# Rescheduling the row sums, the diagonal copies and the scaled-feature step of the normalised-adjacency kernel across ScalarE, VectorE and GpSimd

A Trainium2 kernel in raw Bass, reviewed for correctness before it was run.

## The reference

~~~python
import numpy as np
import jax
import jax.numpy as jnp
def _softmax(x, axis=-1):
    return jax.nn.softmax(x, axis=axis)
def _gelu(x):
    return jax.nn.gelu(x, approximate=True)
def _silu(x):
    return jax.nn.silu(x)
def _sigmoid(x):
    return jax.nn.sigmoid(x)
def _layernorm(x, axis=-1, eps=1e-05):
    m = jnp.mean(x, axis=axis, keepdims=True)
    v = jnp.var(x, axis=axis, keepdims=True)
    return (x - m) / jnp.sqrt(v + eps)
def _scatter_add(tgt, idx, src, axis=0):
    return tgt.at[idx].add(src)
def _segment_sum(src, seg, n):
    return jax.ops.segment_sum(src, seg, n)
kernel_name = 'mk_adj_preln_d1_adj_r2_1dba7e'
def setup_inputs(seed: int=0):
    np.random.seed(seed)
    _w = jnp.asarray
    def _rec_inputs():
        import jax
        import jax.numpy as jnp
        _gk = jax.random.key(seed)
        x = -0.0002928 + 1 * jax.random.normal(jax.random.fold_in(_gk, 1), (4096, 256), jnp.float32)
        _a = jax.random.bernoulli(jax.random.fold_in(_gk, 2), 0.000488281, (4096, 4096))
        _a = jnp.logical_or(_a, jnp.swapaxes(_a, -1, -2))
        _a = jnp.logical_or(_a, jnp.eye(4096, dtype=bool))
        _af = _a.astype(jnp.float32)
        _af = _af * jax.random.uniform(jax.random.fold_in(_gk, 3), (4096, 4096), jnp.float32, 0.05, 1)
        adj = _af
        return (x, adj)
    x, adj = _rec_inputs()
    def _L0_gnn_setup():
        import jax, jax.numpy as jnp
        import numpy as np
        N = 4096
        DIN = 256
        DOUT = 256
        key = jax.random.key(seed)
        k1, k2, k3 = jax.random.split(key, 3)
        x = jax.random.normal(k1, (N, DIN), dtype=jnp.float32)
        adj = jax.random.uniform(k2, (N, N), dtype=jnp.float32)
        W = jax.random.normal(k3, (DIN, DOUT), dtype=jnp.float32) * (1.0 / np.sqrt(DIN))
        b = jnp.zeros((DOUT,), dtype=jnp.float32)
        return {'x': x, 'adj': adj, 'W': W, 'b': b}
    _L0_gnn_all = _L0_gnn_setup()
    _L0_gnn_in = {k: v for k, v in _L0_gnn_all.items() if k in ('W', 'b')}
    del _L0_gnn_all
    return {'x': x, 'adj': adj, 'L0_gnn_W': _L0_gnn_in['W'], 'L0_gnn_b': _L0_gnn_in['b']}
def reference(x, adj, L0_gnn_W, L0_gnn_b):
    import jax
    import jax.numpy as jnp
    def _L0_gnn_ref(x, adj, W, b):
        import jax, jax.numpy as jnp
        import numpy as np
        N = 4096
        DIN = 256
        DOUT = 256
        rowsum = adj.sum(axis=1)
        d_inv_sqrt = jnp.where(rowsum > 0, rowsum ** (-0.5), 0.0)
        normalized_adj = d_inv_sqrt[:, None] * adj * d_inv_sqrt[None, :]
        support = normalized_adj @ x
        out = support @ W + b
        return jax.nn.relu(out)
    h = jnp.maximum(_layernorm(x, axis=-1), 0.0)
    x = x + _L0_gnn_ref(h, adj, L0_gnn_W, L0_gnn_b)
    return x
_drawn_inputs = setup_inputs
def setup_inputs(seed=0):
    import zlib
    import numpy as np
    out = dict(_drawn_inputs(seed))
    spreads = {'L0_gnn_b': (0.0, 0.1)}
    factors = {}
    for name, (base, spread) in spreads.items():
        noise = np.random.default_rng([zlib.crc32(name.encode()), seed]).standard_normal(out[name].shape)
        drawn = base * np.exp(spread * noise) if base else spread * noise
        out[name] = jnp.asarray(drawn.astype(out[name].dtype))
    for name, factor in factors.items():
        out[name] = (out[name] * factor).astype(out[name].dtype)
    return out
~~~

## The kernel before

This version passed the check below.

~~~python
from contextlib import ExitStack
import numpy as np
import concourse.bass as bass
from concourse import mybir
ALU = mybir.AluOpType
ACT = mybir.ActivationFunctionType
AX = mybir.AxisListType
F32 = mybir.dt.float32
BF16 = mybir.dt.bfloat16
F32R = mybir.dt.float32r
P = 128
QN = 4
R = 32
BANK = 512
DMA = 16
EPS = 1e-5
TINY = float(np.finfo(np.float32).tiny)
def at_least(eng, sem, value):
    if not isinstance(value, int) or value > 0:
        eng.wait_ge(sem, value)
def build(nc, x, adj, w, b, out):
    N, D = x.shape
    SPAN = N // QN
    NT = SPAN // R
    TG = 4
    NS = NT // TG
    GW = TG * R
    KD = D // P
    XP = 4
    XT = NT // XP
    AR = 4
    RING = 4
    SUMMED = 5
    FIRST_TAKES = 12
    QA = QN - 1
    SPLIT = 1
    BUSY = 4
    LAG = 2
    adj_rows = adj.rearrange("(q t r) c -> t r q c", q=QN, r=R)
    x_rows = x.rearrange("(q t r) f -> q r t f", q=QN, r=R)
    out_rows = out.rearrange("(q t r) f -> t q r f", q=QN, r=R)
    def left_groups(T):
        return TG * (T * (T - 1) // 2 + T)
    def left_end(n):
        T, s = divmod(n, TG)
        return left_groups(T) + (s + 1) * T
    def right_groups(T):
        return left_groups(NS) + TG * sum(NS - 1 - u for u in range(T + 1, NS - 1))
    def place(k):
        return (NS - 1 - k // TG) * TG + k % TG
    def group_end(k):
        W, s = divmod(k, TG)
        return left_groups(NS) - TG + s + 1 if W == 0 else right_groups(NS - 1 - W) + (s + 1) * W
    def finished(groups):
        return sum(group_end(k) + LAG <= groups for k in range(NT)) if groups > left_groups(NS) else 0
    loads = []
    for T in reversed(range(NS - 1)):
        rows = 4 if NS - 1 - T <= 2 else 2 if NS - 1 - T <= 4 else 1
        loads += [(T, s, rows) for s in range(0, TG, rows)]
    def load_end(u):
        T, s, rows = loads[u]
        return right_groups(T) + (s + rows) * (NS - 1 - T)
    with ExitStack() as ctx:
        def sb(name, shape, dt=F32):
            return ctx.enter_context(nc.sbuf_tensor(name, shape, dt))
        def ps(name, shape):
            return ctx.enter_context(nc.psum_tensor(name, shape, F32))
        def sem(name):
            return ctx.enter_context(nc.semaphore(name))
        w_sb = sb("w_sb", [P, KD, D])
        b_sb = sb("b_sb", [P, D])
        ident = sb("ident", [P, P])
        same_r = sb("same_r", [P, P])
        own_q = sb("own_q", [P, QN])
        minus_half = sb("minus_half", [P, XT])
        stats = sb("stats", [P, NT, 6])
        mean2 = sb("mean2", [P, XT])
        mean_dif = sb("mean_dif", [P, XT])
        mean_dif2 = sb("mean_dif2", [P, XT])
        m2 = sb("m2", [P, XT])
        m2_eps = sb("m2_eps", [P, XT])
        mean = sb("mean", [P, NT])
        var = sb("var", [P, NT])
        rstd = sb("rstd", [P, NT])
        natural = [sb(f"natural{s}", [P, QN, SPAN]) for s in range(TG)]
        diag = [sb(f"diag{s}", [P, QN, GW]) for s in range(TG)]
        at = [sb(f"at{k}", [P, TG, P]) for k in range(RING)]
        hi = [sb(f"hi{k}", [P, TG, P], F32R) for k in range(RING)]
        lo = [sb(f"lo{k}", [P, TG, P], F32R) for k in range(RING)]
        part_sum = sb("part_sum", [P, NT, QN])
        own_part = sb("own_part", [P, QN])
        row_sum = sb("row_sum", [P, 1])
        row_safe = [sb(f"row_safe{e}", [P, 1]) for e in range(2)]
        row_pos = [sb(f"row_pos{e}", [P, 1]) for e in range(2)]
        row_pow = sb("row_pow", [P, 1])
        d = sb("d", [P, NT])
        G = sb("G", [P, NT, 2, D], F32R)
        acc = sb("acc", [P, NT, D])
        x_again = sb("x_again", [P, TG, D])
        result = [sb(f"result{s}", [P, D]) for s in range(TG)]
        def half(k, i):
            return at[k][:, 2 * i:2 * i + 2, :].rearrange("p t r -> p (t r)")
        centred = [half(j // 2, j % 2) for j in range(AR)]
        hT = [half(2 + j // 2, j % 2) for j in range(AR)]
        hi_total, total = w_sb[:, 0, :], w_sb[:, 1, :]
        junk = [x_again[:, 2 * i:2 * i + 2, :].rearrange("p s f -> p (s f)").bitcast(BF16) for i in range(2)]
        bank = ps("bank", [P, TG, BANK])
        ps_hT = [ps(f"ps_hT{j}", [P, BANK]) for j in range(AR)]
        ps_sum = ps_hT[0:2]
        x_landed = [sem(f"x_landed{c}") for c in range(XP)]
        x_again_landed = [sem(f"x_again_landed{s}") for s in range(TG)]
        w_landed = sem("w_landed")
        b_landed = sem("b_landed")
        consts_made = sem("consts_made")
        stats_step = sem("stats_step")
        mean_ready = sem("mean_ready")
        var_ready = sem("var_ready")
        rstd_ready = sem("rstd_ready")
        centred_ready = sem("centred_ready")
        hT_made = sem("hT_made")
        hT_ready = sem("hT_ready")
        hw_made = sem("hw_made")
        hw_ready = sem("hw_ready")
        natural_landed = [sem(f"natural_landed{s}") for s in range(TG)]
        quarter_summed = sem("quarter_summed")
        last_summed = sem("last_summed")
        diag_copied = sem("diag_copied")
        sum_made = sem("sum_made")
        own_summed = sem("own_summed")
        sum_ready = sem("sum_ready")
        pow_done = sem("pow_done")
        d_ready = sem("d_ready")
        G_ready = sem("G_ready")
        at_ready = sem("at_ready")
        hi_ready = sem("hi_ready")
        lo_ready = sem("lo_ready")
        lo_ready2 = sem("lo_ready2")
        group_used = sem("group_used")
        G_hi_made = sem("G_hi_made")
        acc_saved = sem("acc_saved")
        hi_totalled = sem("hi_totalled")
        bank_taken = sem("bank_taken")
        biased_ready = sem("biased_ready")
        result_ready = sem("result_ready")
        stored = [sem(f"stored{s}") for s in range(TG)]
        pool_step = sem("pool_step")
        block = ctx.enter_context(nc.Block())
        def rows_of(eng, groups):
            if groups and 2 * groups % RING == 0:
                with eng.Fori(0, 2) as h:
                    for e in range(2):
                        yield 2 * h + e, e * groups
            else:
                for s in range(TG):
                    yield s, s * groups
        def right_part(slot, i, T):
            width = (NS - 1 - T) * GW
            flat = natural[slot][:, :, :].rearrange("p q c -> p (q c)")
            return flat[:, i * QN * width:(i + 1) * QN * width].rearrange("p (q c) -> p q c", q=QN)
        @block.sync
        def _(sp):
            for c in range(XP):
                for q in range(QN):
                    sp.dma_start(acc[q * R:(q + 1) * R, c * XT:(c + 1) * XT, :],
                                 x_rows[q, :, c * XT:(c + 1) * XT, :]).then_inc(x_landed[c], DMA)
                if c == 0:
                    sp.dma_start(w_sb[:, :, :], w.rearrange("(k p) n -> p k n", p=P)).then_inc(w_landed, DMA)
            for n in range(NT):
                s = n % TG
                if n >= TG:
                    sp.wait_ge(quarter_summed, QA * (n - TG + 1))
                    sp.wait_ge(last_summed, QA * (n - TG + 1))
                    sp.wait_ge(diag_copied, n - TG + 1)
                    if n >= 2 * TG:
                        sp.wait_ge(at_ready, left_end(n - TG))
                for q in range(QN):
                    sp.dma_start(natural[s][q * R:(q + 1) * R, :, :],
                                 adj_rows[n, :, :, q * SPAN:(q + 1) * SPAN]).then_inc(natural_landed[s], DMA)
            sp.dma_start(b_sb[:, :], b.partition_broadcast(P)).then_inc(b_landed, DMA)
            def load_right(u):
                T, s, rows = loads[u]
                for i in range(rows):
                    for q in range(QN):
                        sp.dma_start(right_part(u % TG, i, T)[q * R:(q + 1) * R],
                                     adj_rows[TG * T + s + i, :, :, q * SPAN + GW * (T + 1):(q + 1) * SPAN]
                                     ).then_inc(natural_landed[u % TG], DMA)
            def load_x(k):
                for q in range(QN):
                    sp.dma_start(x_again[q * R:(q + 1) * R, k % TG, :], x_rows[q, :, place(k), :]).then_inc(
                        x_again_landed[k % TG], DMA)
            def store(k):
                sp.wait_ge(result_ready, k + 1)
                for q in range(QN):
                    sp.dma_start(out_rows[place(k), q], result[k % TG][q * R:(q + 1) * R, :]).then_inc(
                        stored[k % TG], DMA)
                if k + TG < NT:
                    load_x(k + TG)
            k = 0
            for u in range(len(loads)):
                free = left_end(NT - TG + u) if u < TG else load_end(u - TG)
                for k in range(k, finished(free - 1)):
                    store(k)
                k = finished(free - 1)
                if u < TG:
                    sp.wait_ge(quarter_summed, QA * (NT - TG + u + 1))
                    sp.wait_ge(last_summed, QA * (NT - TG + u + 1))
                    sp.wait_ge(diag_copied, NT - TG + u + 1)
                sp.wait_ge(at_ready, free)
                load_right(u)
                if u == 1:
                    sp.wait_ge(quarter_summed, QA * NT)
                    for f in range(TG):
                        load_x(f)
            for k in range(k, NT):
                store(k)
            for s in range(TG):
                sp.wait_ge(stored[s], QN * DMA * (NT // TG))
        @block.scalar
        def _(act):
            def sum_quarter(n, q):
                if q == 0:
                    act.wait_ge(natural_landed[n % TG], QN * DMA * (n // TG + 1))
                if q == 0:
                    at_least(act, quarter_summed, QA * n)
                elif q == 1:
                    at_least(act, last_summed, QA * min(n, SUMMED))
                else:
                    act.wait_ge(quarter_summed, QA * n + q - 1)
                nc.scalar.activation(junk[q % 2], natural[n % TG][:, q, :], ACT.Copy,
                                     accum_out=part_sum[:, n, q:q + 1]).then_inc(
                                         *((quarter_summed, 1) if q < QA else (last_summed, QA)))
            def take_hw(t):
                if t % XT == 0:
                    act.wait_ge(rstd_ready, t // XT + 1)
                act.wait_ge(hw_made, t + 1)
                nc.scalar.activation(acc[:, t, :], bank[:, t % AR, 0:D], ACT.Copy,
                                     scale=rstd[:, t:t + 1]).then_inc(hw_ready, 1)
            def round_group(k):
                act.wait_ge(at_ready, k + 1)
                at_least(act, group_used, k - RING + 1)
                nc.scalar.copy(hi[k % RING][:, :, :], at[k % RING][:, :, :]).then_inc(hi_ready, 1)
            for t in range(FIRST_TAKES):
                take_hw(t)
            for n in range(SUMMED):
                for q in range(QN):
                    take_hw(FIRST_TAKES + QN * n + q)
                    sum_quarter(n, q)
            k = 0
            for n in range(NT):
                T, s = divmod(n, TG)
                quarters = list(range(QA)) if SUMMED <= n + 1 < NT else []
                for g in range(T):
                    round_group(k)
                    k += 1
                    if T >= BUSY and quarters:
                        sum_quarter(n + 1, quarters.pop(0))
                if s == TG - 1:
                    for j in range(TG):
                        round_group(k)
                        k += 1
                for q in quarters:
                    sum_quarter(n + 1, q)
            for k in range(k, right_groups(-1)):
                round_group(k)
        @block.gpsimd
        def _(pool):
            step = [0]
            def then(ins):
                step[0] += 1
                ins.then_inc(pool_step, 1)
                pool.wait_ge(pool_step, step[0])
            then(nc.gpsimd.memset(minus_half[:, :], -0.5))
            then(nc.gpsimd.memset(ident[:, :], 0.0))
            then(nc.gpsimd.memset(same_r[:, :], 0.0))
            then(nc.gpsimd.memset(own_q[:, :], 0.0))
            then(nc.gpsimd.affine_select(out=ident[:, :], in_=ident[:, :], compare_op=ALU.not_equal, fill=1.0,
                                         base=0, pattern=[[-1, P]], channel_multiplier=1))
            for q in range(QN):
                v = same_r[:, :].rearrange("p (a r) -> p a r", a=QN)
                then(nc.gpsimd.affine_select(out=v, in_=v, compare_op=ALU.not_equal, fill=1.0,
                                             base=-q * R, pattern=[[0, QN], [-1, R]], channel_multiplier=1))
                then(nc.gpsimd.memset(own_q[q * R:(q + 1) * R, q:q + 1], 1.0))
            pool.sem_inc(consts_made, 1)
            for c in range(XP):
                pool.wait_ge(var_ready, c + 1)
                nc.gpsimd.tensor_tensor(out=rstd[:, c * XT:(c + 1) * XT], in0=var[:, c * XT:(c + 1) * XT],
                                        in1=minus_half[:, :], op=ALU.pow).then_inc(rstd_ready, 1)
            def subtract(k, slot):
                pool.wait_ge(hi_ready, k + 1)
                at_least(pool, group_used, k - RING + 1)
                nc.gpsimd.tensor_tensor(out=lo[slot][:, SPLIT:, :], in0=at[slot][:, SPLIT:, :],
                                        in1=hi[slot][:, SPLIT:, :].bitcast(F32),
                                        op=ALU.subtract).then_inc(lo_ready2, 1)
            for s in range(TG):
                pool.wait_ge(natural_landed[s], QN * DMA)
                nc.gpsimd.tensor_copy(diag[s][:, :, :], natural[s][:, :, 0:GW]).then_inc(diag_copied, 1)
            for T in range(NS):
                for i, (s, j0) in enumerate(rows_of(pool, T)):
                    n = TG * T + s
                    for g in range(max(T, 1)):
                        if g < T:
                            subtract(left_groups(T) + s * T + g, (j0 + g) % RING)
                        if g == min(1, max(T - 1, 0)):
                            pool.wait_ge(sum_ready, n + 1)
                            nc.gpsimd.tensor_tensor(out=row_pow[:, :], in0=row_safe[i % 2][:, :],
                                                    in1=minus_half[:, 0:1], op=ALU.pow).then_inc(pow_done, 1)
                            pool.wait_ge(pow_done, n + 1)
                            nc.gpsimd.tensor_tensor(out=d[:, bass.ds(n, 1)], in0=row_pow[:, :],
                                                    in1=row_pos[i % 2][:, :], op=ALU.mult).then_inc(d_ready, 1)
                for j in range(TG):
                    subtract(left_groups(T) + TG * T + j, j)
            for T in reversed(range(NS - 1)):
                W = NS - 1 - T
                for s, j0 in rows_of(pool, W):
                    for g in range(W):
                        subtract(right_groups(T) + s * W + g, (j0 + g) % RING)
        @block.vector
        def _(dve):
            def moments(c):
                tiles = slice(c * XT, (c + 1) * XT)
                before = c * (XT + 2)
                dve.wait_ge(x_landed[c], QN * DMA)
                for t in range(c * XT, (c + 1) * XT):
                    nc.vector.bn_stats(stats[:, t, :], acc[:, t, :]).then_inc(stats_step, 1)
                dve.wait_ge(stats_step, before + XT)
                st = stats[:, tiles, :]
                nc.vector.tensor_tensor(out=mean2[:, :], in0=st[:, :, 1], in1=st[:, :, 4], op=ALU.add)
                nc.vector.tensor_tensor(out=mean_dif[:, :], in0=st[:, :, 1], in1=st[:, :, 4], op=ALU.subtract)
                nc.vector.tensor_tensor(out=m2[:, :], in0=st[:, :, 2], in1=st[:, :, 5],
                                        op=ALU.add).then_inc(stats_step, 1)
                dve.wait_ge(stats_step, before + XT + 1)
                nc.vector.tensor_scalar(mean[:, tiles], mean2[:, :], 0.5, None, ALU.mult).then_inc(mean_ready, 1)
                nc.vector.tensor_tensor(out=mean_dif2[:, :], in0=mean_dif[:, :], in1=mean_dif[:, :], op=ALU.mult)
                nc.vector.tensor_scalar(m2_eps[:, :], m2[:, :], 1.0 / D, EPS, ALU.mult,
                                        ALU.add).then_inc(stats_step, 1)
                dve.wait_ge(stats_step, before + XT + 2)
                nc.vector.scalar_tensor_tensor(out=var[:, tiles], in0=mean_dif2[:, :], scalar=0.25,
                                               in1=m2_eps[:, :], op0=ALU.mult, op1=ALU.add).then_inc(var_ready, 1)
            def centre(i):
                for j in range(AR):
                    t = AR * i + j
                    at_least(dve, hT_made, t - AR + 1)
                    nc.vector.tensor_scalar(centred[j], acc[:, t, :], mean[:, bass.ds(t, 1)],
                                            0.0, ALU.subtract, ALU.max).then_inc(centred_ready, 1)
            def move_hT(i):
                for j in range(AR):
                    t = AR * i + j
                    dve.wait_ge(hT_made, t + 1)
                    at_least(dve, hw_made, t - AR + 1)
                    nc.vector.tensor_copy(hT[j], ps_hT[j][:, 0:D]).then_inc(hT_ready, 1)
            moments(0)
            dve.wait_ge(mean_ready, 1)
            centre(0)
            centre(1)
            move_hT(0)
            for c in range(1, XP):
                moments(c)
                dve.wait_ge(mean_ready, c + 1)
                with dve.Fori(c * XT // AR, (c + 1) * XT // AR) as i:
                    centre(i)
                    move_hT(i - 1)
            move_hT(NT // AR - 1)
            def subtract(k):
                slot = k % RING
                dve.wait_ge(hi_ready, k + 1)
                at_least(dve, group_used, k - RING + 1)
                nc.vector.tensor_tensor(out=lo[slot][:, 0:SPLIT, :], in0=at[slot][:, 0:SPLIT, :],
                                        in1=hi[slot][:, 0:SPLIT, :].bitcast(F32),
                                        op=ALU.subtract).then_inc(lo_ready, 1)
            def move(k, src):
                at_least(dve, lo_ready, k - RING + 1)
                at_least(dve, lo_ready2, k - RING + 1)
                nc.vector.transpose(at[k % RING][:, :, :].rearrange("p t (q r) -> p q t r", q=QN),
                                    src.rearrange("p q (t c) -> p q t c", c=R)).then_inc(at_ready, 1)
            def row_sums(n):
                dve.wait_ge(sum_made, n + 1)
                nc.vector.tensor_tensor_reduce(
                    out=own_part[:, :], in0=ps_sum[n % 2][:, 0:QN], in1=own_q[:, :], scale=1.0,
                    scalar=0.0, op0=ALU.mult, op1=ALU.add,
                    accum_out=row_sum[:, :]).then_inc(own_summed, 1)
                dve.wait_ge(own_summed, n + 1)
                at_least(dve, d_ready, n - 1)
                nc.vector.tensor_scalar(row_safe[n % 2][:, :], row_sum[:, :], TINY, None, ALU.max)
                nc.vector.tensor_scalar(row_pos[n % 2][:, :], row_sum[:, :], 0.0, None,
                                        ALU.is_gt).then_inc(sum_ready, 1)
            dve.wait_ge(consts_made, 1)
            dve.wait_ge(hw_ready, NT)
            dve.wait_ge(diag_copied, TG)
            dve.wait_ge(last_summed, QA * SUMMED)
            k = 0
            for n in range(NT):
                T, s = divmod(n, TG)
                if n >= TG:
                    dve.wait_ge(natural_landed[s], QN * DMA * (T + 1))
                    at_least(dve, at_ready, left_groups(T - 1) + TG * (T - 1) + s + 1)
                    nc.vector.tensor_copy(diag[s][:, :, :],
                                          natural[s][:, :, T * GW:(T + 1) * GW]).then_inc(diag_copied, 1)
                if n >= SUMMED:
                    nc.vector.tensor_reduce(out=part_sum[:, n, QA:QN], in_=natural[s][:, QA, :], op=ALU.add,
                                            axis=AX.X).then_inc(last_summed, QA)
                if T >= 1:
                    dve.wait_ge(group_used, left_groups(T) - TG + s + 1)
                    nc.vector.tensor_copy(hi_total, bank[:, s, 0:D]).then_inc(hi_totalled, 1)
                    dve.wait_ge(hi_totalled, n - TG + 1)
                    nc.vector.tensor_tensor(out=acc[:, n - TG, :], in0=hi_total, in1=bank[:, s, D:2 * D],
                                            op=ALU.add).then_inc(acc_saved, 1)
                if T == 0:
                    row_sums(n)
                for g in range(T):
                    move(k, natural[s][:, :, g * GW:(g + 1) * GW])
                    if g > 0 or s > 0 and T >= BUSY:
                        subtract(k - 1)
                    k += 1
                    if g == min(1, T - 1):
                        row_sums(n)
                if 0 < T < BUSY or T and s == TG - 1:
                    subtract(k - 1)
                dve.wait_ge(d_ready, n + 1)
                nc.vector.tensor_scalar(G[:, n, 0, :], acc[:, n, :], d[:, n:n + 1], None,
                                        ALU.mult).then_inc(G_hi_made, 1)
                dve.wait_ge(G_hi_made, n + 1)
                nc.vector.scalar_tensor_tensor(
                    out=G[:, n, 1, :], in0=acc[:, n, :], scalar=d[:, n:n + 1],
                    in1=G[:, n, 0, :].bitcast(F32), op0=ALU.mult, op1=ALU.subtract).then_inc(G_ready, 1)
                if s == TG - 1:
                    for j in range(TG):
                        move(k, diag[j][:, :, :])
                        if j > 0:
                            subtract(k - 1)
                        k += 1
                    subtract(k - 1)
            def finish(k):
                t, s = place(k), k % TG
                dve.wait_ge(group_used, group_end(k))
                if k < TG:
                    nc.vector.tensor_copy(hi_total, bank[:, s, 0:D]).then_inc(hi_totalled, 1)
                else:
                    nc.vector.tensor_tensor(out=hi_total, in0=bank[:, s, 0:D], in1=acc[:, t, :],
                                            op=ALU.add).then_inc(hi_totalled, 1)
                dve.wait_ge(hi_totalled, NT - TG + k + 1)
                nc.vector.tensor_tensor(out=total, in0=bank[:, s, D:2 * D], in1=hi_total,
                                        op=ALU.add).then_inc(bank_taken, 1)
                dve.wait_ge(bank_taken, k + 1)
                at_least(dve, stored[s], QN * DMA * (k // TG))
                nc.vector.scalar_tensor_tensor(out=result[s][:, :], in0=total, scalar=d[:, t:t + 1],
                                               in1=b_sb[:, :], op0=ALU.mult, op1=ALU.add).then_inc(biased_ready, 1)
                dve.wait_ge(biased_ready, k + 1)
                dve.wait_ge(x_again_landed[s], QN * DMA * (k // TG + 1))
                nc.vector.scalar_tensor_tensor(out=result[s][:, :], in0=result[s][:, :], scalar=0.0,
                                               in1=x_again[:, s, :], op0=ALU.max, op1=ALU.add).then_inc(result_ready, 1)
            dve.wait_ge(acc_saved, NT - TG)
            dve.wait_ge(b_landed, DMA)
            landed = [NT // TG] * TG
            for u, (T, s0, rows) in enumerate(loads):
                slot = u % TG
                landed[slot] += rows
                dve.wait_ge(natural_landed[slot], QN * DMA * landed[slot])
                for i in range(rows):
                    for g in range(NS - 1 - T):
                        move(k, right_part(slot, i, T)[:, :, g * GW:(g + 1) * GW])
                        if k > left_groups(NS):
                            subtract(k - 1)
                        k += 1
                        for f in range(finished(k - 1), finished(k)):
                            finish(f)
            subtract(k - 1)
            for f in range(finished(k), NT):
                finish(f)
        @block.tensor
        def _(pe):
            def transpose_rows(i):
                for j in range(AR):
                    t = AR * i + j
                    pe.wait_ge(centred_ready, t + 1)
                    at_least(pe, hT_ready, t - AR + 1)
                    for f in range(KD):
                        last = nc.tensor.transpose(ps_hT[j][:, f * P:(f + 1) * P], centred[j][:, f * P:(f + 1) * P],
                                                   ident[:, :])
                    last.then_inc(hT_made, 1)
            def project(i):
                for j in range(AR):
                    t = AR * i + j
                    pe.wait_ge(hT_ready, t + 1)
                    at_least(pe, hw_ready, t - AR + 1)
                    for f in range(KD):
                        last = nc.tensor.matmul(bank[:, j, 0:D], hT[j][:, f * P:(f + 1) * P], w_sb[:, f, :],
                                                start=(f == 0), stop=(f == KD - 1))
                    last.then_inc(hw_made, 1)
            pe.wait_ge(consts_made, 1)
            pe.wait_ge(w_landed, DMA)
            transpose_rows(0)
            transpose_rows(1)
            project(0)
            with pe.Fori(1, NT // AR - 1) as i:
                transpose_rows(i + 1)
                project(i)
            project(NT // AR - 1)
            def multiply(k, slot, s, g, first, last):
                pe.wait_ge(hi_ready, k + 1)
                for j in range(TG):
                    nc.tensor.matmul(bank[:, s, :], hi[slot][:, j, :],
                                     G[:, g * TG + j, :, :].rearrange("p a f -> p (a f)"),
                                     start=(first and j == 0), stop=False)
                pe.wait_ge(lo_ready, k + 1)
                for j in range(TG):
                    if j == SPLIT:
                        pe.wait_ge(lo_ready2, k + 1)
                    mm = nc.tensor.matmul(bank[:, s, D:2 * D], lo[slot][:, j, :], G[:, g * TG + j, 0, :],
                                          start=False, stop=(last and j == TG - 1))
                mm.then_inc(group_used, 1)
            pe.wait_ge(hw_ready, NT)
            pe.wait_ge(hT_ready, NT)
            for T in range(NS):
                for i, (s, j0) in enumerate(rows_of(pe, T)):
                    n = TG * T + s
                    pe.wait_ge(quarter_summed, QA * (n + 1))
                    pe.wait_ge(last_summed, QA * (n + 1))
                    at_least(pe, own_summed, n - 1)
                    nc.tensor.matmul(ps_sum[i % 2][:, 0:QN], same_r[:, :], part_sum[:, n, :],
                                     start=True, stop=True).then_inc(sum_made, 1)
                    if T >= 1:
                        pe.wait_ge(acc_saved, n - TG + 1)
                    for g in range(T):
                        multiply(left_groups(T) + s * T + g, (j0 + g) % RING, s, g, g == 0, False)
                pe.wait_ge(G_ready, TG * (T + 1))
                for s in range(TG):
                    multiply(left_groups(T) + TG * T + s, s, s, T, T == 0, True)
            for T in reversed(range(NS - 1)):
                W = NS - 1 - T
                for s, j0 in rows_of(pe, W):
                    pe.wait_ge(bank_taken, TG * (W - 1) + s + 1)
                    for g in range(W):
                        multiply(right_groups(T) + s * W + g, (j0 + g) % RING, s, T + 1 + g, g == 0, g == W - 1)
INPUTS = ["x", "adj", "L0_gnn_W", "L0_gnn_b"]
def kernel(**inputs):
    import concourse.bacc as bacc
    from concourse.bass_utils import run_bass_kernel_spmd
    nc = bacc.Bacc("TRN2", target_bir_lowering=False, num_devices=1)
    arrays, args = {}, []
    for name in INPUTS:
        a = np.ascontiguousarray(inputs[name])
        arrays[f"in_{name}"] = a
        args.append(nc.dram_tensor(f"in_{name}", a.shape, mybir.dt.from_np(a.dtype), kind="ExternalInput").ap())
    out = nc.dram_tensor("out", arrays["in_x"].shape, F32, kind="ExternalOutput").ap()
    build(nc, *args, out)
    r = run_bass_kernel_spmd(nc, [arrays], core_ids=[0])
    return r.results[0]["out"]
~~~

## The change

The change rebalances the row-sum work and takes waits off VectorE's critical path. ScalarE now sums all four quarters only for the first three rows, and VectorE sums the last quarter of every later row, from row 4 on one row ahead of its use. The first four rows become a software-pipelined prelude in which `make_G(n - 1)` runs behind `row_sums(n)`. In the main loop the diagonal copies also move one row ahead, and the degree computation moves from the second to the fourth group of a row, so its inputs should be ready when they are needed.

~~~diff
--- before.py
+++ after.py
@@ -30,12 +30,14 @@
     XT = NT // XP
     AR = 4
     RING = 4
     SUMMED = 5
-    FIRST_TAKES = 12
+    WHOLE = 3
     QA = QN - 1
+    FIRST_TAKES = 6
     SPLIT = 1
     BUSY = 4
+    D_AT = 3
     LAG = 2
     adj_rows = adj.rearrange("(q t r) c -> t r q c", q=QN, r=R)
     x_rows = x.rearrange("(q t r) f -> q r t f", q=QN, r=R)
     out_rows = out.rearrange("(q t r) f -> t q r f", q=QN, r=R)
@@ -222,9 +224,9 @@
                     act.wait_ge(natural_landed[n % TG], QN * DMA * (n // TG + 1))
                 if q == 0:
                     at_least(act, quarter_summed, QA * n)
                 elif q == 1:
-                    at_least(act, last_summed, QA * min(n, SUMMED))
+                    at_least(act, last_summed, QA * min(n, WHOLE))
                 else:
                     act.wait_ge(quarter_summed, QA * n + q - 1)
                 nc.scalar.activation(junk[q % 2], natural[n % TG][:, q, :], ACT.Copy,
                                      accum_out=part_sum[:, n, q:q + 1]).then_inc(
@@ -240,12 +242,16 @@
                 at_least(act, group_used, k - RING + 1)
                 nc.scalar.copy(hi[k % RING][:, :, :], at[k % RING][:, :, :]).then_inc(hi_ready, 1)
             for t in range(FIRST_TAKES):
                 take_hw(t)
+            t = FIRST_TAKES
             for n in range(SUMMED):
-                for q in range(QN):
-                    take_hw(FIRST_TAKES + QN * n + q)
+                for q in range(QN if n < WHOLE else QA):
+                    take_hw(t)
+                    t += 1
                     sum_quarter(n, q)
+            for t in range(t, NT):
+                take_hw(t)
             k = 0
             for n in range(NT):
                 T, s = divmod(n, TG)
                 quarters = list(range(QA)) if SUMMED <= n + 1 < NT else []
@@ -299,9 +305,9 @@
                     n = TG * T + s
                     for g in range(max(T, 1)):
                         if g < T:
                             subtract(left_groups(T) + s * T + g, (j0 + g) % RING)
-                        if g == min(1, max(T - 1, 0)):
+                        if g == min(D_AT, max(T - 1, 0)):
                             pool.wait_ge(sum_ready, n + 1)
                             nc.gpsimd.tensor_tensor(out=row_pow[:, :], in0=row_safe[i % 2][:, :],
                                                     in1=minus_half[:, 0:1], op=ALU.pow).then_inc(pow_done, 1)
                             pool.wait_ge(pow_done, n + 1)
@@ -385,51 +391,70 @@
                                         ALU.is_gt).then_inc(sum_ready, 1)
             dve.wait_ge(consts_made, 1)
             dve.wait_ge(hw_ready, NT)
             dve.wait_ge(diag_copied, TG)
-            dve.wait_ge(last_summed, QA * SUMMED)
-            k = 0
-            for n in range(NT):
+            dve.wait_ge(last_summed, QA * WHOLE)
+            def sum_last(n):
                 T, s = divmod(n, TG)
-                if n >= TG:
-                    dve.wait_ge(natural_landed[s], QN * DMA * (T + 1))
-                    at_least(dve, at_ready, left_groups(T - 1) + TG * (T - 1) + s + 1)
-                    nc.vector.tensor_copy(diag[s][:, :, :],
-                                          natural[s][:, :, T * GW:(T + 1) * GW]).then_inc(diag_copied, 1)
-                if n >= SUMMED:
-                    nc.vector.tensor_reduce(out=part_sum[:, n, QA:QN], in_=natural[s][:, QA, :], op=ALU.add,
-                                            axis=AX.X).then_inc(last_summed, QA)
-                if T >= 1:
-                    dve.wait_ge(group_used, left_groups(T) - TG + s + 1)
-                    nc.vector.tensor_copy(hi_total, bank[:, s, 0:D]).then_inc(hi_totalled, 1)
-                    dve.wait_ge(hi_totalled, n - TG + 1)
-                    nc.vector.tensor_tensor(out=acc[:, n - TG, :], in0=hi_total, in1=bank[:, s, D:2 * D],
-                                            op=ALU.add).then_inc(acc_saved, 1)
-                if T == 0:
-                    row_sums(n)
-                for g in range(T):
-                    move(k, natural[s][:, :, g * GW:(g + 1) * GW])
-                    if g > 0 or s > 0 and T >= BUSY:
-                        subtract(k - 1)
-                    k += 1
-                    if g == min(1, T - 1):
-                        row_sums(n)
-                if 0 < T < BUSY or T and s == TG - 1:
-                    subtract(k - 1)
+                dve.wait_ge(natural_landed[s], QN * DMA * (T + 1))
+                nc.vector.tensor_reduce(out=part_sum[:, n, QA:QN], in_=natural[s][:, QA, :], op=ALU.add,
+                                        axis=AX.X).then_inc(last_summed, QA)
+            def keep_diag(n):
+                T, s = divmod(n, TG)
+                dve.wait_ge(natural_landed[s], QN * DMA * (T + 1))
+                at_least(dve, at_ready, left_groups(T - 1) + TG * (T - 1) + s + 1)
+                nc.vector.tensor_copy(diag[s][:, :, :],
+                                      natural[s][:, :, T * GW:(T + 1) * GW]).then_inc(diag_copied, 1)
+            def make_G(n):
                 dve.wait_ge(d_ready, n + 1)
                 nc.vector.tensor_scalar(G[:, n, 0, :], acc[:, n, :], d[:, n:n + 1], None,
                                         ALU.mult).then_inc(G_hi_made, 1)
                 dve.wait_ge(G_hi_made, n + 1)
                 nc.vector.scalar_tensor_tensor(
                     out=G[:, n, 1, :], in0=acc[:, n, :], scalar=d[:, n:n + 1],
                     in1=G[:, n, 0, :].bitcast(F32), op0=ALU.mult, op1=ALU.subtract).then_inc(G_ready, 1)
+            for n in range(TG):
+                if n >= WHOLE:
+                    sum_last(n)
+                row_sums(n)
+                if n > 0:
+                    make_G(n - 1)
+            make_G(TG - 1)
+            k = 0
+            for n in range(TG - 1, NT):
+                T, s = divmod(n, TG)
+                if T >= 1:
+                    dve.wait_ge(group_used, left_groups(T) - TG + s + 1)
+                    nc.vector.tensor_copy(hi_total, bank[:, s, 0:D]).then_inc(hi_totalled, 1)
+                    dve.wait_ge(hi_totalled, n - TG + 1)
+                    nc.vector.tensor_tensor(out=acc[:, n - TG, :], in0=hi_total, in1=bank[:, s, D:2 * D],
+                                            op=ALU.add).then_inc(acc_saved, 1)
+                    for g in range(T):
+                        move(k, natural[s][:, :, g * GW:(g + 1) * GW])
+                        if g > 0 or s > 0 and T >= BUSY:
+                            subtract(k - 1)
+                        k += 1
+                        if g == min(D_AT, T - 1):
+                            row_sums(n)
+                    if T < BUSY or s == TG - 1:
+                        subtract(k - 1)
+                if n + 1 < NT and (s < TG - 1 or T >= BUSY):
+                    sum_last(n + 1)
+                if s < TG - 1:
+                    keep_diag(n + 1)
+                if T >= 1:
+                    make_G(n)
                 if s == TG - 1:
                     for j in range(TG):
                         move(k, diag[j][:, :, :])
                         if j > 0:
                             subtract(k - 1)
                         k += 1
                     subtract(k - 1)
+                    if n + 1 < NT:
+                        if T < BUSY:
+                            sum_last(n + 1)
+                        keep_diag(n + 1)
             def finish(k):
                 t, s = place(k), k % TG
                 dve.wait_ge(group_used, group_end(k))
                 if k < TG:
~~~

## The check

The check is the build for the chip, then a run in the instruction-level simulator with its race detector on. The run must end, and the outputs must be finite and agree with the reference within bounds. The ways it can end:

A. it passes
B. a data race: two accesses to the same memory (SBUF, PSUM or DRAM) that nothing orders, a PSUM bank conflict among them
C. a semaphore race: a wait that different increments can meet, or an increment or clear that is not ordered with a wait and can change what the wait sees
D. deadlock or hang: instructions wait on each other for ever, whether the build finds the cycle, the simulator stops, or the run times out
E. NaN or inf turns up in an output or on the way
F. wrong values: finite, but they differ from the reference by more than the check allows
G. a read of memory that was never written or still holds another tile's data, or an access out of bounds
H. the build refuses the kernel: no space, an operand or instruction that the hardware rules do not allow, or a check of the builder such as low-precision accumulation
I. the chip stops the program with an error

## The review, before the run

Constants: NT=32, TG=4, NS=8, QA=3, RING=4, WHOLE=3, SUMMED=5, D_AT=3.

**ScalarE takes.** There are 6 takes first, then 3·4 + 2·3 = 18 among the sums, then 24..31. All 32 are issued in order, and t = 0, 8, 16, 24 still wait on `rstd_ready`. Safe.

**`last_summed`.** ScalarE adds 3 for each of rows 0..2, giving 9. VectorE passes `dve.wait_ge(last_summed, QA * WHOLE)` before its first increment for row 3. `sum_last` then runs once per row 3..31 in row order: row 3 in the prelude, row 4 at n=3, then row n+1 at row n. No mixed increments can meet a wait.

**`junk`.** For n >= 4, q=1 follows the previous row's q=1, covered by `quarter_summed >= 3n` at q=0. Safe.

**Start-up deadlock.** ScalarE blocks on row 4 after 22 takes. Row 4 needs `diag_copied >= 1`, so GpSimd must finish four `rstd` chunks, so VectorE must reach `moments(3)`. That needs `hw_made >= 16`, which needs only `hw_ready >= 12`. Safe.

**`natural` reuse.** SP's waits are unchanged. `sum_last(n+1)` needs row n+1 landed, which depends only on row n-3 and older. Safe.

**`diag`.** Rows 4..31 are each copied once, so `diag_copied` ends at 32. `keep_diag` waits for the old slot's move through `at_ready`. Safe.

**`D_AT`.** VectorE and GpSimd use the same `min(D_AT, T-1)`. At T=4, GpSimd's subtract of the last group needs `group_used` only up to the previous row's last group. VectorE's deferred subtract of that group runs at g=0. For T>=5, `move` at g=4 needs `lo_ready` of group g=0, issued at g=1. No cycle.

**G and acc.** `make_G` covers rows 0..3 in the prelude and 4..31 in the loop. The `G_ready`, `acc_saved` and `hi_totalled` counts are unchanged.

**PSUM.** `ps_sum` alternates two banks behind `own_summed >= n-1`. Safe.

**Numerics and uninitialised reads.** Sums stay fp32, and every `part_sum` column is written before its matmul.

**Least trusted: single-buffered scratch in the prelude.** Previously `make_G(n)` followed `row_sums(n)` and waited `d_ready >= n+1`. That wait also ordered reuse of `row_sum` and `row_pow`. Now `row_sums(n)` runs before `make_G(n - 1)`.

- VectorE: row 0's two `tensor_scalar` operations read `row_sum`. With n=0, `if n > 0` skips `make_G`, so row 1's `tensor_tensor_reduce` is the next instruction and overwrites `row_sum` through `accum_out`. Its only wait is `sum_made >= 2`. TensorE can signal that early, because `at_least(pe, own_summed, n - 1)` is a wait for 0 at n=1. No semaphore carries completion of row 0's readers.
- GpSimd: row 0's multiply reads `row_pow` and signals `d_ready` 1. Row 1's `pow` rewrites `row_pow` after `sum_ready >= 2`. `row_sums(1)` waits for `d_ready >= 0`, so nothing proves the multiply finished. For rows 2 and 3, `sum_ready` 3 and 4 prove only `d_ready >= 1` and `>= 2`, one short each time.

`row_safe` and `row_pos` have two buffers and the `d_ready >= n-1` guard. `row_sum` and `row_pow` have neither.

These are same-engine write-after-read pairs. In hardware they are probably harmless, since each lane or core works in order on its own partitions. The open question is whether the race detector accepts program order alone. The kernel elsewhere guards such pairs: `move` waits on VectorE's own `lo_ready`, `keep_diag` on its own `at_ready`, and ScalarE orders writes to dummy `junk`. No unguarded pair of this kind was found in the passing version. That favours a report, without certainty.

Chances: A 0.38, B 0.51, C 0.02, D 0.04, E 0.01, F 0.02, G 0.01, H 0.01, I 0.00.

Forecast: B

## The result

The version failed with a data race.

~~~text
RaceCondition: Single-core race (core 0)
WRITE(row_sum) without proper synchronization with prior op READ(row_sum) which is DVE instruction #128, but this WRITE is only synchronized with DVE instructions through #126.
Prior Instruction I-3309 : DVE TensorScalarPtr out=[dt.float32@row_pos0_set:[[1, 128], [1, 1]]] in=[dt.float32@row_sum_set:[[1, 128], [1, 1]], 0] op0=AluOpType.is_gt reverse0=False op1=AluOpType.bypass reverse1=False apply_transpose=False is_tensor_scalar_addr=False is_scalar_tensor_tensor=False is_tensor_tensor_scan=False negate_second_output=False  update:S[sum_ready]++1
Current Instruction I-3311 : DVE TENSOR_TENSOR_REDUCE wait:S[sum_made]>=2 out=[dt.float32@own_part_set:[[4, 128], [1, 4]], dt.float32@row_sum_set:[[1, 128], [1, 1]]] in=[dt.float32@ps_hT1_set:[[512, 128], [1, 4]], dt.float32@own_q_set:[[4, 128], [1, 4]], 0, 1] isa_opcode=174 verify=True op_name=TENSOR_TENSOR_REDUCE rd1_en=True subdim=0 shape=CustomDveShape.TTSS imm2=0.0 row=1 perf_max=0 stateful=False 
~~~

## The repair

A later version passed the same check. Against the failing version:

~~~diff
--- before.py
+++ after.py
@@ -94,7 +94,7 @@
         row_sum = sb("row_sum", [P, 1])
         row_safe = [sb(f"row_safe{e}", [P, 1]) for e in range(2)]
         row_pos = [sb(f"row_pos{e}", [P, 1]) for e in range(2)]
-        row_pow = sb("row_pow", [P, 1])
+        row_pow = [sb(f"row_pow{e}", [P, 1]) for e in range(2)]
         d = sb("d", [P, NT])
         G = sb("G", [P, NT, 2, D], F32R)
         acc = sb("acc", [P, NT, D])
@@ -307,11 +307,12 @@
                         if g < T:
                             subtract(left_groups(T) + s * T + g, (j0 + g) % RING)
                         if g == min(D_AT, max(T - 1, 0)):
+                            at_least(pool, d_ready, n - 1)
                             pool.wait_ge(sum_ready, n + 1)
-                            nc.gpsimd.tensor_tensor(out=row_pow[:, :], in0=row_safe[i % 2][:, :],
+                            nc.gpsimd.tensor_tensor(out=row_pow[i % 2][:, :], in0=row_safe[i % 2][:, :],
                                                     in1=minus_half[:, 0:1], op=ALU.pow).then_inc(pow_done, 1)
                             pool.wait_ge(pow_done, n + 1)
-                            nc.gpsimd.tensor_tensor(out=d[:, bass.ds(n, 1)], in0=row_pow[:, :],
+                            nc.gpsimd.tensor_tensor(out=d[:, bass.ds(n, 1)], in0=row_pow[i % 2][:, :],
                                                     in1=row_pos[i % 2][:, :], op=ALU.mult).then_inc(d_ready, 1)
                 for j in range(TG):
                     subtract(left_groups(T) + TG * T + j, j)
@@ -380,6 +381,7 @@
                                     src.rearrange("p q (t c) -> p q t c", c=R)).then_inc(at_ready, 1)
             def row_sums(n):
                 dve.wait_ge(sum_made, n + 1)
+                at_least(dve, sum_ready, n)
                 nc.vector.tensor_tensor_reduce(
                     out=own_part[:, :], in0=ps_sum[n % 2][:, 0:QN], in1=own_q[:, :], scale=1.0,
                     scalar=0.0, op0=ALU.mult, op1=ALU.add,
~~~

## Which parts matter

Each of these was run through the same check:

- only the part of the repair at lines 310 to 314 (from `pool.wait_ge(sum_ready, n + 1)`) of the failing version: was refused by the build ("IndexError: too many indices for AP: access pattern is 1-dimensional, but 2 were indexed /   line 571, in kernel: build(nc, *args, out) /   line 271, in build: @block.gpsimd")
- only the part of the repair at lines 383 to 383 (from `nc.vector.tensor_tensor_reduce(`) of the failing version: failed with a data race ("RaceCondition: Single-core race (core 0) / WRITE(row_pow) without proper synchronization with prior op READ(row_pow) which is Pool instruction #28, but this WRITE is only synchronized with Pool instructions through #27. / Prior Instruction I-1861 :  PL TensorTensor wait:S[pow_done]>=1 out=[dt.float32@d_set:[[32, 128], [1, 1]]] in=[dt.float32@row_pow_set:[[1, 128], [1, 1]], dt.float32@row_pos0_set:[[1, 128], [1, 1]]] op=AluOpType.mult  update:S[d_ready]++1")
- the repair without its part at lines 97 to 97 (from `row_pow = sb("row_pow", [P, 1])`) of the failing version: was refused by the build ("IndexError: too many indices for AP: access pattern is 1-dimensional, but 2 were indexed /   line 572, in kernel: build(nc, *args, out) /   line 271, in build: @block.gpsimd")
- the repair without its part at lines 383 to 383 (from `nc.vector.tensor_tensor_reduce(`) of the failing version: failed with a data race, as before

## Why

The fault is the new prelude order together with two single-buffered scratch tensors, `row_sum` and `row_pow`:

`row_sums(n)`
`if n > 0:`
`make_G(n - 1)`

Before the change, `make_G(n)`'s work came after `row_sums(n)` in the same trip and began with `dve.wait_ge(d_ready, n + 1)`. GpSimd raises `d_ready` to n+1 only after `pool.wait_ge(sum_ready, n + 1)`, and `sum_ready` is raised by the second reader of `row_sum`. So one wait proved that row n's readers had finished before row n+1 rewrote `row_sum`.

In the prelude that proof arrives a row too late. At n=0 no `make_G` runs, so VectorE goes from row 0's two `tensor_scalar` operations to row 1's `tensor_tensor_reduce`. That operation waits only for `sum_made` 2. TensorE can give this without row 0's readers, because `at_least(pe, own_summed, n - 1)` is no wait at n=1. `at_least(dve, d_ready, n - 1)` comes after the reduce.

The message matches. The current instruction waits `S[sum_made]>=2` and reads `ps_hT1`, so it is row 1. The prior one writes `row_pos0` and updates `sum_ready`, and only row 0 comes before row 1, so it is row 0. VectorE's own `dve.wait_ge(own_summed, n + 1)` covers row 0's reduce but neither reader, which is consistent with "only synchronized with DVE instructions through #126".

For `row_sum` the gap is at row 1. `make_G(n - 1)` runs after `row_sums(n)` and waits through `G_hi_made` for its own `tensor_scalar`, an instruction later than row n's readers. By the tool's count of instructions per engine, that orders `row_sums(2)` and `row_sums(3)` after the readers of the row before them, although `d_ready` is one row short there. From row 4 on, `make_G` of the previous row always precedes `row_sums`, so the old proof holds again.

`row_pow` has the same gap on GpSimd. Row 1's `pow` waits for `sum_ready` 2, which now proves nothing about row 0's multiply. This was a second fault hidden behind the first. With only the line at 383 repaired, the tool reported `WRITE(row_pow)` against Pool instruction #28, a multiply that waits `S[pow_done]>=1` and reads `row_pos0`. That is row 0's multiply.

Two pieces of the repair matter:

- `at_least(dve, sum_ready, n)` before the reduce makes row n wait for row n-1's last reader. Without it the race returns as before.
- The two `row_pow` buffers with the lines at 310 to 314 put the earlier reader two rows back. `d_ready` n-1 covers that reader.

Each piece is needed. The tensor declaration and its indexed uses belong together: the uses without the declaration were refused with an IndexError, which says nothing about races, and the declaration without the uses was not run.

Both pieces cure the order: one is a real wait, and the other is separate storage with a wait.

The separate need for `at_least(pool, d_ready, n - 1)` is not settled. `sum_ready` n+1 already follows VectorE's own `at_least(dve, d_ready, n - 1)`, so the two buffers alone may be enough (not run). A single `row_pow` with `at_least(pool, d_ready, n)` should also do (not run).

The moved `sum_last` and `keep_diag`, `WHOLE`, `FIRST_TAKES` and `D_AT` were left as they were by the repair, and the later version passed.

## On a chip

Probably only the checker objects, but nothing shown measures it. The Trainium skill's VectorE page (DVE perf modes) measures harm for a same-engine read after a write without a semaphore, not for this write after a read. Its GPSIMD reference has each core work through its own partitions in order, and here `pow` and the multiply touch the same partitions.

## The review in hindsight

The forecast was right, and the deciding step was sound. The review asked what else the old `d_ready >= n+1` wait had ordered, then followed row 1's reduce back to "Its only wait is `sum_made >= 2`". It named both tensors, including `row_pow`, which the tool reported only once the first race was repaired.

One sentence is loose: "No semaphore carries completion of row 0's readers." `sum_ready` does carry it, since the second reader increments it. What was missing was a wait on it by VectorE before the reduce, and the repair adds exactly that wait. The review worked out rows 2 and 3 for `row_pow`, where the gap is real, and did not go on to `row_sum`, where VectorE's own `G_hi_made` wait in `make_G` comes after the earlier readers.

The 0.38 kept for a pass rested on whether the detector accepts program order on one engine. The review's own survey, that the passing version guarded every such pair it looked at, already spoke against that.

## What to carry to other kernels

When a consumer step is moved a trip later to pipeline a loop, list every buffer whose reuse its wait protected, including scratch on the same engine and on the engine that answers it. A wait that served one tensor by name may have ordered several others in passing. This race detector does not take program order on VectorE or GpSimd as ordering a compute instruction's write after an earlier one's read. It stops at the first pair, so look for the same pattern on the other engines before calling one repair enough.
